# A change to a kernel

A Trainium2 kernel in raw Bass. Each change is traced through the code before it is run; then its result is given, and at the end why.

## The inputs

From the reference program:

~~~python
kernel_name = 'mk_hybrid_d1_jaxref_r8_850f54'
~~~

The reference program's inputs, by name, type and shape:

~~~text
L0_attn_a_x: float32 [2, 1024, 128]
L0_attn_a_norm_w: float32 [128]
L0_attn_a_in_w: float32 [512, 128]
L0_attn_a_in_b: float32 [512]
L0_attn_a_dwa_k: float32 [256, 1, 4]
L0_attn_a_dwa_b: float32 [256]
L0_attn_a_A: float32 [256, 16]
L0_attn_a_Bm: float32 [16, 256]
L0_attn_a_sym_k: float32 [256, 1, 9]
L0_attn_a_sym_b: float32 [256]
L0_attn_a_pw_w: float32 [256, 256]
L0_attn_a_pw_b: float32 [256]
L0_attn_a_ha_w: float32 [128, 256]
L0_attn_a_ha_b: float32 [128]
L0_attn_a_hb_w: float32 [128, 256]
L0_attn_a_hb_b: float32 [128]
L0_attn_a_fuse_w: float32 [256, 256]
L0_attn_a_fuse_b: float32 [256]
L0_attn_a_out_w: float32 [128, 256]
L0_attn_a_out_b: float32 [128]
L0_attn_b_qkv_w: float32 [384, 128]
L0_attn_b_qkv_b: float32 [384]
L0_attn_b_out_w: float32 [128, 128]
L0_attn_b_out_b: float32 [128]
L0_ffn_fast_b: float32 [16, 16]
L0_ffn_w_fc: float32 [512, 128]
L0_ffn_w_proj: float32 [128, 512]
L0_ffn_u: float32 [512, 16]
L0_ffn_v: float32 [16, 128]
L0_ffn_gate: float32 []
~~~

## The kernel

This version passes the check below. Parts that the changes do not touch are left out, as marked.

~~~python
# ... lines 1 to 8 stand in the diff
P = 128
B, L, D = 2, 1024, 128
NT = B * L // P
BT = L // P
CH = 512
NCH = B * L // CH
TC = CH // P
DI = 2 * D
KC = DI // P
DS = 16
DC = 4
KS = 9
PAD = 4
LP = L + 2 * PAD
HID = 512
KH = HID // P
RANK = 16
H, HD = 16, 8
# ... lines 27 to 73 stand in the diff
WIDE_IN = 0
IN_ORDER = [(0, 2), (0, 3), (1, 2), (1, 3), (0, 0), (0, 1), (1, 0), (1, 1)]
WIDE_Y = WIDE_IN + 4 * NCH
# ... lines 77 to 87 stand in the diff
    ctx = ExitStack()
    with ctx:
        def sb(name, shape, dt=F32):
            return ctx.enter_context(nc.sbuf_tensor(name, shape, dt))
        def sem(name):
            return ctx.enter_context(nc.semaphore(name))
# ... lines 94 to 98 left out
        bm_n = sb("bm_n", [DS, DI])
# ... lines 100 to 111 left out
        vec_n = sb("vec_n", [NVEC, P])
# ... lines 113 to 115 left out
        ident = sb("ident", [P, P])
        vcol = sb("vcol", [P, NVEC])
# ... lines 118 to 124 stand in the diff
        fc_T = sb("fc_T", [P, HID])
        z_s = sb("z_s", [RANK, HID])
        xy = sb("xy", [P, DI + DS])
# ... lines 128 to 142 left out
        xr = sb("xr", [P, NT, D])
        h = sb("h", [P, NT, D])
        hT = sb("hT", [P, B * L])
        gate = sb("gate", [P, B, KC, L])
        val = sb("val", [P, B, KC, LP])
        acc = sb("acc", [P, B, KC, L])
        us = sb("us", [P, B, LP])
        st = sb("st", [P, 4, NT, 6])
        mv = sb("mv", [P, 4, NT, 2])
        small = sb("small", [P, 4, 8, NT])
# ... lines 153 to 196 stand in the diff
        xr_coef, xr_ready = sem("xr_coef"), sem("xr_ready")
        turn_mm, turned = sem("turn_mm"), sem("turned")
        wide_mm, wide_read = sem("wide_mm"), sem("wide_read")
        tok_mm, tok_read = sem("tok_mm"), sem("tok_read")
# ... lines 201 to 214 stand in the diff
        out_dst = out.rearrange("b (i p) d -> p (b i) d", p=P)
        vectors = [(at, v.rearrange("(m p) -> m p", p=P)) for at, v in (
            (IN_B, in_b), (SYM_B, sym_b), (DWA_B, dwa_b), (PW_B, pw_b), (HA_B, ha_b), (HB_B, hb_b), (FU_B, fuse_b),
            (NORM, norm_w))]
        q_k_biases = [(at, qkv_b.rearrange("(a h w d) -> w a h d", a=1, w=3, d=HD)[w]) for at, w in ((BQ, 0), (BK, 1))]
        block = ctx.enter_context(nc.Block())
        @block.sync
        def _(sp):
# ... lines 223 to 241 left out
            sp.dma_start(gate_n[:, :], gate_d.broadcast_to([RANK, 1])).then_inc(s_w_ffn, 16)
            sp.wait_ge(pads_ready, 5)
            for b in range(B):
                sp.wait_ge(u_read, 2 * (b + 1))
                for t in range(DC):
                    at = PAD + 1 - t
# ... lines 248 to 280 stand in the diff
                sp.wait_ge(scr_done[i], STORED)
# ... lines 282 to 284 left out
            load_quad(1)
# ... lines 286 to 292 stand in the diff
                    load_quad(n + 2)
# ... lines 294 to 296 left out
                if n + 1 < NQ:
# ... lines 298 to 303 left out
        def _(pool):
# ... lines 305 to 308 left out
            for w in range(3):
                src = qkv_w.rearrange("(h w d) e -> w h d e", w=3, d=HD)[w]
# ... lines 311 to 313 left out
            pool.dma_start(ob_bc[:, :], out_b.rearrange("(a d) -> a d", a=1).broadcast_to([P, D])).then_inc(s_w_att, 16)
            src = qkv_b.rearrange("(a h w d) -> w a h d", a=1, w=3, d=HD)[2].broadcast_to([P, H, HD])
            pool.dma_start(bv_bc[:, :].rearrange("p (h d) -> p h d", d=HD), src).then_inc(s_w_att, 16)
            edges = val[:, :, :, :].rearrange("p b k l -> p (b k) l")
            pool.memset(edges[:, :, 0:PAD], 0.0).then_inc(pads_ready, 1)
            pool.memset(edges[:, :, PAD + L:LP], 0.0).then_inc(pads_ready, 1)
# ... lines 320 to 325 stand in the diff
                                   ALU.mult, ALU.add).then_inc(xr_step, 1)
            pool.wait_ge(s_w_att, 16 * 7)
            for i in range(NT):
                pool.wait_ge(xr_step, i + 1)
                pool.tensor_tensor(xr[:, i, :], xr[:, i, :], ob_bc[:, :], ALU.add).then_inc(xr_ready, 1)
            for j in range(1, KS):
                pool.wait_ge(tap_ready, j + 1)
                if j > 1:
                    pool.wait_ge(tap_added, j - 1)
# ... lines 335 to 386 stand in the diff
        @block.scalar
        def _(act):
            act.dma_start(in_n[:, :, :], in_w.rearrange("(m p) d -> p m d", p=P)).then_inc(s_w_in, 16)
            for at, v in vectors[:5]:
                act.dma_start(vec_n[at:at + v.shape[0], :], v).then_inc(s_vec, 16)
            def root(f, lo, hi, k=0):
# ... lines 393 to 397 left out
            def ev(k, dst, src, func=ACT.Copy, **kw):
                act.wait_ge(setup_mm, k)
                act.activation(dst, src, func, **kw).then_inc(setup_ev, 1)
            def flat(w):
                return w[:, :, :].rearrange("p m o -> p (m o)")
# ... lines 403 to 443 left out
            act.wait_ge(wide_read, WIDE_IN + 8 * B)
# ... lines 445 to 452 stand in the diff
            tap(2)
            ev(7, u_T[:, :], bank(6)[0:RANK, :])
            ev(8, flat(wp_T), bank(7))
            silu(0)
            tap(3)
            ev(9, xy[:, :], bank(0)[:, 0:DI + DS])
# ... lines 459 to 475 left out
            for o in range(KC):
                act.wait_ge(setup_mm, 18)
                act.activation(cb[:, o:o + 1], bank(0)[:, o:o + 1], ACT.Identity,
                               bias=vcol[:, FU_B + o:FU_B + o + 1]).then_inc(setup_ev, 1)
            silu(1)
            def stds(f, c):
                act.wait_ge(var_ready, VAR0[f] + c + 1)
                root(f, TC * c, TC * (c + 1))
            def first_parts(c):
                for w in range(2):
                    i = WIDE_QK + 2 * c + w
# ... lines 487 to 498 stand in the diff
                    act.wait_ge(wide_mm, i + 1)
                    if sq0 + n >= NR:
                        act.wait_ge(sq_ready, sq0 + n - NR + 1)
                    act.activation(relu[:, n % NR, :], bank(2 + i % 4), ACT.Relu).then_inc(wide_read, 1)
# ... lines 503 to 515 left out
            stds(2, 1)
# ... lines 517 to 556 stand in the diff
            stds(3, 2)
            turn_copy(TURN_F2 + 1)
            stds(3, 3)
            for c in range(NCH):
                rectify(c, WIDE_F2, KH * NCH)
# ... lines 562 to 564 left out
        def _(dve):
# ... lines 566 to 709 left out
            def qkv_out(c):
                tiles = slice(TC * c, TC * (c + 1))
# ... lines 712 to 721 stand in the diff
                                  bv_bc[:, :].unsqueeze(1).broadcast_to([P, TC, D]), ALU.add).then_inc(tok_read, 1)
# ... lines 723 to 737 left out
            for c in range(NCH):
# ... lines 739 to 744 left out
                chunk_stats(2, c)
# ... lines 746 to 785 stand in the diff
                for g in quads:
                    src = attn[:, GQ * b + g, TC * q:TC * (q + 1), :].rearrange("p d (j w) -> p d j w", j=QH)
                    dve.tensor_copy(dst[:, g, :, :, :], src).then_inc(attn_flat, 1)
            def projected(c):
                dve.wait_ge(ao_biased, c + 1)
# ... lines 791 to 826 stand in the diff
            norm(3, 1)
            projected(2)
            projected(3)
# ... lines 830 to 837 left out
        def _(pe):
# ... lines 839 to 897 left out
            for i, src in enumerate((hb_n, ha_n)):
                for k in range(KC):
                    at = (2 * i + k) * P
                    mm = pe.transpose(bank(2)[:, at:at + P], src[:, k * P:(k + 1) * P], ident[:, :])
            mm.then_inc(setup_mm, 1)
            for a in range(2):
                for o in range(KC):
                    at = a * DI + o * P
                    mm = pe.transpose(bank(3)[:, at:at + P], fu_n[:, o, a * P:(a + 1) * P], ident[:, :])
            mm.then_inc(setup_mm, 1)
# ... lines 908 to 915 stand in the diff
            pe.transpose(bank(5)[:, 3 * P:4 * P], ao_n[:, :], ident[:, :]).then_inc(setup_mm, 1)
            causal(1)
            pe.wait_ge(u_read, 2 * B)
            pe.wait_ge(s_w_ffn, 16 * 4)
            for m in range(KH):
                mm = pe.transpose(bank(6)[0:RANK, m * P:(m + 1) * P], u_n[:, m, :], ident[:, :])
# ... lines 922 to 1019 left out
            v(2)
# ... lines 1021 to 1125 stand in the diff
            turn_h(3, TURN_F2 + 1)
            fc(0, TURN_F2, WIDE_F2)
            for c in range(NCH):
                if c + 2 < NCH:
# ... lines 1130 to 1139 left out
def kernel(**inputs):
# ... lines 1141 to 1145 left out
    for name in _INS:
# ... lines 1147 to 1150 left out
        args.append(nc.dram_tensor(f"in_{name}", a.shape, mybir.dt.from_np(a.dtype), kind="ExternalInput").ap())
# ... lines 1152 to 1155 left out
~~~

## The check

Each version is built for the chip and then run in the instruction-level simulator with its race detector on. The run must end, and the outputs must be finite and agree with the reference within bounds. A version can fail by a data race, a semaphore race, a deadlock, NaN or inf, wrong values, a read of memory that it has not written, or a refusal by the build. The simulator fills memory that was never written with NaN and refuses most reads of bytes that still belong to an earlier tile.

## Change 1, to the kernel above

~~~diff
--- before.py
+++ after.py
@@ -1,8 +1,9 @@
+import itertools
 from contextlib import ExitStack
 import concourse.bass as bass
 from concourse import mybir
 F32 = mybir.dt.float32
-BF16 = mybir.dt.bfloat16
+F32R = mybir.dt.float32r
 ALU = mybir.AluOpType
 ACT = mybir.ActivationFunctionType
 AX = mybir.AxisListType
@@ -27,47 +28,58 @@
 QH = 4
 GQ = H // QH
 NQ = B * GQ
-PARTS = 3
-QK_ROWS = PARTS * PARTS * HD
-SHIFT_ROW = QK_ROWS
-ROWS = 96
+PARTS = 2
+RJ = 2
+HALF = 64
+SHIFT_ROW = HALF - PARTS
 NBUF = 3
+NV = 2
 VW = 32
+VPAD = 16
+VB = VPAD + VW
 EPS_LN, EPS_RMS = 1e-5, 1e-6
 SCALE = float(HD) ** -0.5
-STEPS = 2 * BT
+NI = 2 * NQ
 NR = 3
 NPB = 4
-ORDER = "emememevm"
 EBANKS = (0, 1, 3)
-E_MORE = 24
-MBANKS = (4, 5, 6, 7)
-COPY_O_AFTER = 0
-MS = ORDER.count("m")
+O_BANK = 2
+MBANKS = ((4, 5), (6, 7))
 HT = QH * TC
-NU = 2 * HT
-LEAD = 16
-MQ = 2 * (NU + 2)
-M0 = NU + LEAD
-ROW_MAX_AT = 1
-TURN_MAX_AT = 3
+NU = NI * HT
+LEAD = 8
+TURN_MAX_AT = 2
 TURN_O_AT = 2
-O_NUMBER = (TURN_O_AT * MS, (BT + TURN_O_AT) * MS + 2)
-O_NUMBER_LAST = (TURN_O_AT * MS, NU - LEAD + 2)
-O_LAST = M0 + (NQ - 1) * MQ + NU - LEAD + 3
+COPY_O_AFTER = 2
+HEADS = (2, 3, 0, 1)
+def plan():
+    e, m = itertools.count(), itertools.count()
+    exps, turned_max, units, turned_o = {}, {}, {}, {}
+    for u in range(HT + LEAD):
+        if u == HT + TURN_MAX_AT:
+            turned_max[0] = next(e)
+        units[u] = next(m)
+    for hn in range(NI):
+        for s in range(BT):
+            u = HT * (hn + 1) + LEAD + 2 * s
+            if u % HT == TURN_MAX_AT and hn + 1 < NI:
+                turned_max[hn + 1] = next(e)
+            if s == TURN_O_AT and hn % 2 == 0 and hn:
+                turned_o[hn // 2 - 1] = next(m)
+            for j in HEADS:
+                exps[hn, s, j] = next(e)
+            if u < NU:
+                units[u], units[u + 1] = next(m), next(m)
+    turned_o[NQ - 1] = next(m)
+    return exps, turned_max, units, turned_o
+E_EXP, E_TURN_MAX, M_UNIT, M_TURN_O = plan()
+PROJECT_AT = (2, 3)
+SHIFT = 16 * PARTS * 2
+LOADS = 16 * 3 * PARTS * 2
 STORED = 16 * 2 * PARTS
-NEGATED = [NU + TURN_MAX_AT]
-for n in range(NQ):
-    for half in range(2):
-        units = (half + 1) * NU - LEAD + TURN_MAX_AT * (n < NQ - 1)
-        outputs = sum(units > at * MS for at in (TURN_O_AT, BT + TURN_O_AT))
-        NEGATED.append(M0 + n * MQ + units + outputs + half)
-PROJECT_AT = (11, 12)
-SHIFT = 16 * PARTS
-assert MQ % len(MBANKS) == 0 and M0 % len(MBANKS) == 0 and MS * BT == NU and LEAD % MS == 0
-assert STEPS % NPB == 0 and QH * STEPS % len(EBANKS) == 1
 IN_B, SYM_B, DWA_B, PW_B, HA_B, HB_B, FU_B, NORM, BQ, BK = 0, 4, 6, 8, 10, 11, 12, 14, 15, 16
 NVEC = 17
+ROW_B = 2 * P + KC * DS
 TURN_MIX, TURN_F1, TURN_QKV, TURN_F2 = (NCH * i for i in range(4))
 TOK_MIX, TOK_F1, TOK_V, TOK_AO, TOK_F2 = [0, 1, 2, 3], [4, 5, 7, 9], [6, 8, 10, 11], [12, 13, 14, 15], [16, 17, 18, 19]
 VAR0 = (0, 1, 1 + NCH, 1 + 2 * NCH)
@@ -77,11 +89,10 @@
 WIDE_F1 = WIDE_Y + KC * NCH
 WIDE_QK = WIDE_F1 + KH * NCH
 WIDE_F2 = WIDE_QK + 2 * NCH
-def exp_bank(n0, e, last):
-    if not last or e < E_MORE:
-        return EBANKS[(n0 + e) % 3], 3
-    ring = [EBANKS[(n0 + E_MORE + i) % 3] for i in range(3)] + [4, 5]
-    return ring[(e - E_MORE) % 5], 3 if e < E_MORE + 5 else 5
+def e_bank(slot):
+    return EBANKS[slot % len(EBANKS)]
+def m_banks(slot):
+    return MBANKS[slot % 2]
 def build(nc, ins, out):
     x_d, norm_w, in_w, in_b, dwa_k, dwa_b, A_d, Bm_d, sym_k, sym_b, pw_w, pw_b, ha_w, ha_b, hb_w, hb_b, \
         fuse_w, fuse_b, out_w, out_b, qkv_w, qkv_b, ao_w, ao_b, fb_d, wfc_d, wproj_d, u_d, v_d, gate_d = ins
@@ -118,7 +129,8 @@
         in_T = sb("in_T", [P, 4, D])
         hh_T = sb("hh_T", [P, 4, P])
         fu_T = sb("fu_T", [P, 2, DI])
-        ob_T = sb("ob_T", [P, 2 * P + 2 * DS])
+        ob_T = sb("ob_T", [P, ROW_B + NVEC])
+        vec_p = sb("vec_p", [NVEC, P])
         att_T = sb("att_T", [P, 4, P])
         u_T = sb("u_T", [RANK, HID])
         wp_T = sb("wp_T", [P, KH, D])
@@ -153,44 +165,42 @@
         xr_c = sb("xr_c", [P, NT])
         r2_buf = acc[:, :, :, :].rearrange("p b k l -> p b (k l)").rearrange("p b (m c) -> p b m c", m=KH)
         gate_f = gate[:, :, :, :].rearrange("p b k l -> p (b k l)")
-        val_h = val[:, :, :, :].rearrange("p b k l -> p (b k l)").bitcast(BF16)
+        val_f = val[:, :, :, :].rearrange("p b k l -> p (b k l)")
         v_tok = us[:, :, :].rearrange("p b l -> p (b l)")[:, 0:NT * H * HD].rearrange("p (i d) -> p i d", i=NT)
-        qt = [sb(f"qt{r}", [ROWS, 2, QH, CH], BF16)[:, :, :, :] for r in range(NBUF - 1)]
-        kt = [sb(f"kt{r}", [ROWS, 2, QH, CH], BF16)[:, :, :, :] for r in range(NBUF - 1)]
-        for i, buf in enumerate((qt, kt)):
-            buf.append(val_h[0:ROWS, i * QH * L:(i + 1) * QH * L].rearrange("p (h j t) -> p h j t", h=2, j=QH))
-        v4 = [sb(f"v4_{r}", [P, BT, QH, VW]) for r in range(NBUF)]
-        ones_rows = xr[:, :, :].rearrange("p i d -> p (i d)").bitcast(BF16)[0:PARTS, :]
+        qt = [sb(f"qt{r}", [P, 2, RJ, CH], F32R) for r in range(NBUF)]
+        kt = [sb(f"kt{r}", [P, RJ, 2, CH], F32R) for r in range(NBUF)]
+        v4 = [val_f[:, r * BT * QH * VB:(r + 1) * BT * QH * VB].rearrange("p (t j w) -> p t j w", t=BT, j=QH)
+              for r in range(NV)]
+        ones_rows = xr[:, :, :].rearrange("p i d -> p (i d)")[0:PARTS, :]
         pexp = [gate[:, 0, :, :], gate[:, 1, :, :], acc[:, 0, :, :], acc[:, 1, :, :]]
         pexp = [b.rearrange("p k l -> p (k l)").rearrange("p (j c) -> p j c", j=QH) for b in pexp]
         o_sb = sb("o_sb", [P, CH])
-        o_rc = sb("o_rc", [P, TC, QH])
+        o_rc = sb("o_rc", [P, TC, QH, 2])
         attn = sb("attn", [P, NQ, HD, QH * BT])
         relu = gate_f[:, 0:NR * CH].rearrange("p (i c) -> p i c", i=NR)
-        qk_r = gate_f[:, NR * CH:(NR + 2) * CH].rearrange("p (w c) -> p w c", w=2)
         attn_f = attn[:, :, :, :].rearrange("p n d w -> p (n d w)")
-        qk_s = [attn_f[:, 0:PARTS * CH], gate_f[:, (NR + 2) * CH:(NR + 2 + PARTS) * CH]]
-        qk_s = [b.bitcast(BF16).rearrange("p (w i c) -> p w i c", w=2, i=PARTS) for b in qk_s]
+        qk_s = [attn_f[:, 0:2 * PARTS * CH], gate_f[:, NR * CH:(NR + 2 * PARTS) * CH]]
+        qk_s = [b.rearrange("p (w i c) -> p w i c", w=2, i=PARTS) for b in qk_s]
         u_rows = h[:, :, :].rearrange("p i d -> p (i d)").rearrange("p (b l) -> p b l", b=B)
         tap_bufs = [attn_f[:, i * CH:(i + 1) * CH] for i in range(4)]
-        mx = sb("mx", [P, 2, HT, 2])
-        mx_row = sb("mx_row", [P, HT])
+        mx = sb("mx", [P, 2, HT])
         nm = sb("nm", [HT, P])
-        nr = sb("nr", [HT, P])
-        nm_s = sb("nm_s", [HT, PARTS, P], BF16)
-        ps = [ctx.enter_context(nc.psum_tensor(f"ps{i}", [P, CH], F32)) for i in range(8)]
+        nm_s = sb("nm_s", [HT, PARTS, P])
+        ps = [ctx.enter_context(nc.psum_tensor(f"ps{i}", [P, 2 * CH], F32)) for i in range(4)]
         def bank(i):
-            return ps[i][:, :]
+            return ps[i // 2][:, i % 2 * CH:(i % 2 + 1) * CH]
+        def pair(i):
+            return ps[i // 2][:, :]
         def tap_buf(j):
             return tap_bufs[(j - 1) % 4]
-        q_scr = nc.dram_tensor("q_scr", [PARTS, GQ * HD, NCH, QH, CH], BF16, kind="Internal").ap()
-        k_scr = nc.dram_tensor("k_scr", [PARTS, GQ * HD, NCH, QH, CH], BF16, kind="Internal").ap()
+        q_scr = nc.dram_tensor("q_scr", [PARTS, B, 2, 2 * GQ * HD, RJ, CH], F32, kind="Internal").ap()
+        k_scr = nc.dram_tensor("k_scr", [PARTS, B, 2 * GQ * HD, RJ, 2, CH], F32, kind="Internal").ap()
         s_x = [sem(f"s_x{c}") for c in range(NCH)]
         s_w_in, s_w_taps, s_w_mix, s_vec = sem("s_w_in"), sem("s_w_taps"), sem("s_w_mix"), sem("s_vec")
         s_w_tern, s_w_ffn, s_w_att = sem("s_w_tern"), sem("s_w_ffn"), sem("s_w_att")
         ident_zero, ident_ready, pads_ready = sem("ident_zero"), sem("ident_ready"), sem("pads_ready")
-        consts_ready, v4_zero, v4_ones = sem("consts_ready"), sem("v4_zero"), sem("v4_ones")
-        dve_step, rc_ready, shift_step, xr_step = sem("dve_step"), sem("rc_ready"), sem("shift_step"), sem("xr_step")
+        vec_turned, consts_ready, v4_zero, v4_ones = sem("vec_turned"), sem("consts_ready"), sem("v4_zero"), sem("v4_ones")
+        dve_step, rc_ready, xr_step = sem("dve_step"), sem("rc_ready"), sem("xr_step")
         setup_mm, setup_ev, tern_ready, ua_ready = sem("setup_mm"), sem("setup_ev"), sem("tern_ready"), sem("ua_ready")
         us_in = [sem(f"us_in{b}") for b in range(B)]
         var_ready, std_ready, xn_ready = sem("var_ready"), sem("std_ready"), sem("xn_ready")
@@ -201,14 +211,13 @@
         u_mm, u_read, conv_done, silu_done = sem("u_mm"), sem("u_read"), sem("conv_done"), sem("silu_done")
         tap_ready, tap_added = sem("tap_ready"), sem("tap_added")
         sq_ready = sem("sq_ready")
-        part0_ready, part1_ready, split_ready = sem("part0_ready"), sem("part1_ready"), sem("split_ready")
+        part0_ready = sem("part0_ready")
         scr_done = [sem(f"scr_done{i}") for i in range(2)]
         qk_in = [sem(f"qk_in{r}") for r in range(NBUF)]
         shift_in, v4_ready = sem("shift_in"), sem("v4_ready")
-        exp_mm, exp_done, pv_mm = sem("exp_mm"), sem("exp_done"), sem("pv_mm")
+        e_mm, e_read, pv_mm = sem("e_mm"), sem("e_read"), sem("pv_mm")
         o_copied = sem("o_copied")
-        m_mm, m_read, rows_ready, max_step = sem("m_mm"), sem("m_read"), sem("rows_ready"), sem("max_step")
-        shift_split = sem("shift_split")
+        m_mm, m_read, nm_ready, shift_split = sem("m_mm"), sem("m_read"), sem("nm_ready"), sem("shift_split")
         attn_flat = sem("attn_flat")
         ao_biased, stored = sem("ao_biased"), sem("stored")
         x_src = x_d.rearrange("b (i p) d -> p (b i) d", p=P)
@@ -248,33 +257,42 @@
                     sp.dma_start(us[32 * t:32 * t + 32, b, at:at + L],
                                  u_rows[32 * t:32 * t + 32, b, :]).then_inc(us_in[b], 16)
             def store_parts(c):
-                for w, scr in ((0, q_scr), (1, k_scr)):
-                    sp.wait_ge(split_ready, 2 * c + w + 1)
+                b, half = divmod(c, 2)
+                for w, scr in ((0, q_scr[:, b, half, :, :, :]), (1, k_scr[:, b, :, :, half, :])):
+                    sp.wait_ge(wide_read, WIDE_QK + 2 * c + w + 1)
                     for i in range(PARTS):
-                        sp.dma_start(scr[i, :, c, :, :].rearrange("x j t -> j x t"),
+                        sp.dma_start(scr[i, :, :, :].rearrange("x j t -> (x j) t"),
                                      qk_s[c % 2][:, w, i, :]).then_inc(scr_done[c % 2], 16)
             def load_quad(n):
                 b, g = divmod(n, GQ)
-                rows = slice(g * HD, (g + 1) * HD)
-                for i in range(PARTS):
-                    at = i * PARTS * HD
-                    src = q_scr[i, rows, 2 * b:2 * b + 2, :, :].rearrange("d h j t -> d (h j t)")
-                    dst = qt[n % NBUF][at:at + PARTS * HD, :, :, :].rearrange("x h j t -> x (h j t)")
-                    sp.dma_start(dst, src.unsqueeze(1).broadcast_to([HD, PARTS, QH * L])).then_inc(qk_in[n % NBUF], 16)
-                    src = k_scr[:, rows, 2 * b:2 * b + 2, :, :].rearrange("i d h j t -> d i (h j t)")
-                    dst = kt[n % NBUF][at:at + PARTS * HD, :, :, :].rearrange("x h j t -> x (h j t)")
-                    sp.dma_start(dst, src).then_inc(qk_in[n % NBUF], 16)
+                for a in range(2):
+                    rows = slice((a * GQ + g) * HD, (a * GQ + g + 1) * HD)
+                    for i in range(PARTS):
+                        at = a * HALF + i * PARTS * HD
+                        src = k_scr[:, b, rows, :, :, :].rearrange("i d j h t -> d i (j h t)")
+                        dst = kt[n % NBUF][at:at + PARTS * HD, :, :, :].bitcast(F32)
+                        sp.dma_start(dst.rearrange("x j h t -> x (j h t)"), src).then_inc(qk_in[n % NBUF], 16)
+                        for half in range(2):
+                            src = q_scr[i, b, half, rows, :, :].rearrange("d j t -> d (j t)")
+                            dst = qt[n % NBUF][at:at + PARTS * HD, half, :, :].bitcast(F32)
+                            sp.dma_start(dst.rearrange("x j t -> x (j t)"),
+                                         src.unsqueeze(1).broadcast_to([HD, PARTS, RJ * CH])).then_inc(
+                                             qk_in[n % NBUF], 16)
             def load_shift(hn):
                 sp.wait_ge(shift_split, hn + 1)
                 n, half = divmod(hn, 2)
-                for i in range(PARTS):
-                    dst = qt[n % NBUF][SHIFT_ROW + i:SHIFT_ROW + i + 1, half, :, :]
-                    sp.dma_start(dst.rearrange("a j (k p) -> a (j k) p", p=P),
-                                 nm_s[:, i, :]).then_inc(shift_in, 16)
+                for a in range(2):
+                    for i in range(PARTS):
+                        at = a * HALF + SHIFT_ROW + i
+                        dst = qt[n % NBUF][at:at + 1, half, :, :].bitcast(F32)
+                        sp.dma_start(dst.rearrange("a j (k p) -> a (j k) p", p=P),
+                                     nm_s[a * HT // 2:(a + 1) * HT // 2, i, :]).then_inc(shift_in, 16)
             sp.wait_ge(consts_ready, 2 * NBUF + 1)
             for r in range(NBUF):
-                sp.dma_start(kt[r][SHIFT_ROW:SHIFT_ROW + PARTS, :, :, :].rearrange("i h j t -> i (h j t)"),
-                             ones_rows).then_inc(qk_in[r], 16)
+                for a in range(2):
+                    at = a * HALF + SHIFT_ROW
+                    sp.dma_start(kt[r][at:at + PARTS, :, :, :].bitcast(F32).rearrange("i j h t -> i (j h t)"),
+                                 ones_rows).then_inc(qk_in[r], 16)
             store_parts(0)
             store_parts(1)
             for i in range(2):
@@ -286,7 +304,7 @@
             load_shift(0)
             for n in range(NQ):
                 if 1 <= n and n + 2 < NQ:
-                    sp.wait_ge(exp_mm, STEPS * QH * n)
+                    sp.wait_ge(e_mm, E_EXP[2 * n - 1, BT - 1, HEADS[-1]] + 1)
                     if n + 2 == GQ:
                         for i in range(2):
                             sp.wait_ge(scr_done[i], 2 * STORED)
@@ -320,6 +338,9 @@
             pool.memset(us[:, :, :], 0.0).then_inc(pads_ready, 1)
             pool.memset(ua[:, :, :], 0.0).then_inc(pads_ready, 1)
             pool.memset(y1rep[:, :], 0.0).then_inc(pads_ready, 1)
+            pool.wait_ge(s_vec, 16 * 10)
+            pool.tensor_copy(vec_p[:, :].rearrange("n (a x j) -> n a j x", a=2, j=RJ),
+                             vec_n[:, :].rearrange("n (a j x) -> n a j x", a=2, j=RJ)).then_inc(vec_turned, 1)
             pool.wait_ge(xr_coef, 2)
             for i in range(NT):
                 pool.tensor_scalar(xr[:, i, :], x[:, i, :], xr_c[:, i:i + 1], small[:, 0, 6, i:i + 1],
@@ -335,52 +356,37 @@
                 dst = acc[:, B - 1, KC - 1, CH:L]
                 pool.tensor_tensor(dst, dst, tap_buf(j), ALU.add).then_inc(tap_added, 1)
             pool.wait_ge(tok_read, TOK_MIX[-1] + 1)
+            for r in range(NV):
+                pool.memset(v4[r][:, :, :, :], 0.0).then_inc(v4_zero, 1)
+            pool.wait_ge(v4_zero, NV)
             for r in range(NBUF):
-                pool.memset(v4[r][:, :, :, :], 0.0).then_inc(v4_zero, 1)
-            pool.wait_ge(v4_zero, NBUF)
-            for r in range(NBUF):
-                pool.memset(qt[r][64:ROWS, :, :, :].bitcast(F32), 0.0).then_inc(consts_ready, 1)
-                pool.memset(kt[r][64:ROWS, :, :, :].bitcast(F32), 0.0).then_inc(consts_ready, 1)
-            pool.wait_ge(consts_ready, 2 * NBUF)
+                pool.memset(qt[r][:, :, :, :].bitcast(F32), 0.0).then_inc(consts_ready, 1)
+                pool.memset(kt[r][:, :, :, :].bitcast(F32), 0.0).then_inc(consts_ready, 1)
             pool.memset(ones_rows, 1.0).then_inc(consts_ready, 1)
-            pool.wait_ge(consts_ready, 2 * NBUF + 1)
-            for r in range(NBUF):
-                pool.memset(v4[r][:, :, :, HD:HD + 1], 1.0).then_inc(v4_ones, 1)
-            pool.wait_ge(v4_ones, NBUF)
+            for r in range(NV):
+                pool.memset(v4[r][:, :, :, VPAD + HD:VPAD + HD + 1], 1.0).then_inc(v4_ones, 1)
+            pool.wait_ge(v4_ones, NV)
             for c in range(NCH):
                 tiles = slice(TC * c, TC * (c + 1))
                 pool.wait_ge(xn_ready, NCH * 2 + c + 1)
                 pool.tensor_tensor(x[:, tiles, :], x[:, tiles, :],
                                    aob_bc[:, :].unsqueeze(1).broadcast_to([P, TC, D]), ALU.add).then_inc(ao_biased, 1)
-                for w in range(2):
-                    pool.wait_ge(part1_ready, 2 * c + w + 1)
-                    parts = qk_s[c % 2][:, w, :, :]
-                    pool.tensor_tensor(parts[:, 2, :], qk_r[:, w, :], parts[:, 1, :],
-                                       ALU.subtract).then_inc(split_ready, 1)
             pool.wait_ge(tok_read, TOK_V[-1] + 1)
             def quad_v(n):
                 b, g = divmod(n, GQ)
-                if n >= NBUF:
-                    pool.wait_ge(pv_mm, STEPS * (n - NBUF + 1))
+                if n >= NV:
+                    pool.wait_ge(pv_mm, 2 * BT * (n - NV + 1))
                 src = v_tok[:, b * BT:(b + 1) * BT, :].rearrange("p c (j g d) -> p g c j d", g=GQ, d=HD)
-                pool.tensor_copy(v4[n % NBUF][:, :, :, 0:HD], src[:, g, :, :, :]).then_inc(v4_ready, 1)
+                pool.tensor_copy(v4[n % NV][:, :, :, VPAD:VPAD + HD], src[:, g, :, :, :]).then_inc(v4_ready, 1)
             def split_shift(hn):
-                pool.wait_ge(m_read, NEGATED[hn] + 1)
-                if hn:
-                    pool.wait_ge(shift_in, hn * SHIFT)
-                pool.tensor_copy(nm_s[:, 0, :], nm[:, :]).then_inc(shift_step, 1)
-                pool.wait_ge(shift_step, hn * 3 + 1)
-                pool.tensor_tensor(nr[:, :], nm[:, :], nm_s[:, 0, :], ALU.subtract).then_inc(shift_step, 1)
-                pool.wait_ge(shift_step, hn * 3 + 2)
-                pool.tensor_copy(nm_s[:, 1, :], nr[:, :]).then_inc(shift_step, 1)
-                pool.wait_ge(shift_step, hn * 3 + 3)
-                pool.tensor_tensor(nm_s[:, 2, :], nr[:, :], nm_s[:, 1, :], ALU.subtract).then_inc(shift_split, 1)
-            for n in range(NBUF):
-                quad_v(n)
+                pool.wait_ge(nm_ready, hn + 1)
+                pool.tensor_tensor(nm_s[:, 1, :], nm[:, :], nm_s[:, 0, :], ALU.subtract).then_inc(shift_split, 1)
+            quad_v(0)
+            quad_v(1)
             split_shift(0)
             for n in range(NQ):
-                if 1 <= n and n + 2 < NQ:
-                    quad_v(n + 2)
+                if 1 <= n and n + 1 < NQ:
+                    quad_v(n + 1)
                 split_shift(2 * n + 1)
                 if n + 1 < NQ:
                     split_shift(2 * n + 2)
@@ -445,8 +451,12 @@
             causal_out(0)
             ev(3, flat(hh_T), bank(2))
             ev(4, flat(fu_T), bank(3))
-            ev(5, ob_T[:, :], bank(4)[:, 0:2 * P + 2 * DS])
-            ev(6, flat(att_T), bank(5))
+            ev(5, ob_T[:, :], bank(4)[:, 0:ROW_B + NVEC])
+            for w in range(2):
+                act.wait_ge(setup_mm, 6)
+                act.activation(att_T[:, w, :].rearrange("p (a x j) -> p a j x", a=2, j=RJ),
+                               bank(5)[:, w * P:(w + 1) * P].rearrange("p (a j x) -> p a j x", a=2, j=RJ), ACT.Copy)
+            ev(6, flat(att_T)[:, 2 * P:4 * P], bank(5)[:, 2 * P:4 * P])
             tap(0)
             tap(1)
             causal_out(1)
@@ -487,12 +497,8 @@
                     act.wait_ge(wide_mm, i + 1)
                     if c >= 2:
                         act.wait_ge(scr_done[c % 2], STORED * (c // 2))
-                    act.activation(qk_s[c % 2][:, w, 0, :], bank(2 + i % 4), ACT.Identity,
-                                   bias=vcol[:, BQ + w:BQ + w + 1]).then_inc(part0_ready, 1)
-            def second_parts(c):
-                for w in range(2):
-                    act.wait_ge(wide_read, WIDE_QK + 2 * c + w + 1)
-                    act.activation(qk_s[c % 2][:, w, 1, :], qk_r[:, w, :], ACT.Copy).then_inc(part1_ready, 1)
+                    act.activation(qk_s[c % 2][:, w, 0, :].bitcast(F32R), bank(2 + i % 4), ACT.Identity,
+                                   bias=ob_T[:, ROW_B + BQ + w:ROW_B + BQ + w + 1]).then_inc(part0_ready, 1)
             def rectify(c, wide0, sq0):
                 for m in range(KH):
                     i, n = wide0 + KH * c + m, KH * c + m
@@ -517,40 +523,44 @@
             rectify(3, WIDE_F1, 0)
             first_parts(0)
             turn_copy(TURN_QKV + 1)
-            second_parts(0)
             stds(2, 2)
             first_parts(1)
-            second_parts(1)
             stds(2, 3)
             turn_copy(TURN_QKV + 2)
             first_parts(2)
             turn_copy(TURN_QKV + 3)
-            second_parts(2)
             first_parts(3)
-            second_parts(3)
-            def copy_o(hn, turned_at):
-                act.wait_ge(pv_mm, hn * BT + BT)
-                if turned_at is not None:
-                    act.wait_ge(m_mm, turned_at)
-                act.activation(o_sb[:, :], bank(2), ACT.Copy).then_inc(o_copied, 1)
-            def quad(n0, trip, first, last):
-                n = trip * NBUF + n0
-                for s in range(STEPS):
-                    if not (first and s < NPB):
-                        act.wait_ge(pv_mm, n * STEPS + (s - NPB + 1))
-                    for j in range(QH):
-                        act.wait_ge(exp_mm, n * (STEPS * QH) + (s * QH + j + 1))
-                        act.activation(pexp[s % NPB][:, j, :], bank(exp_bank(n0, s * QH + j, last)[0]), ACT.Exp,
-                                       scale=SCALE).then_inc(exp_done, 1)
-                        if s == 1 and j == COPY_O_AFTER and not first:
-                            copy_o(n * 2 - 1, n * MQ + (M0 - MQ + O_NUMBER[1] + 1))
-                        if s == BT + 1 and j == COPY_O_AFTER:
-                            copy_o(n * 2, None if first else n * MQ + (M0 + O_NUMBER[0] + 1))
-            quad(0, 0, True, False)
-            for n in range(1, NQ - 1):
-                quad(n, 0, False, False)
-            quad(NQ - 1, 0, False, True)
-            copy_o(2 * NQ - 1, M0 + (NQ - 1) * MQ + O_NUMBER_LAST[1] + 1)
+            def negate(hn):
+                act.wait_ge(e_mm, E_TURN_MAX[hn] + 1)
+                if hn:
+                    act.wait_ge(shift_in, hn * SHIFT)
+                src = bank(e_bank(E_TURN_MAX[hn]))[0:HT, 0:P]
+                act.activation(nm[:, :], src, ACT.Copy, scale=-1.0)
+                act.activation(nm_s[:, 0, :].bitcast(F32R), src, ACT.Copy, scale=-1.0).then_inc(e_read, 1)
+                act.wait_ge(e_read, E_TURN_MAX[hn] + 1)
+                act.sem_inc(nm_ready, 1)
+            def copy_o(n):
+                act.wait_ge(pv_mm, (n + 1) * 2 * BT)
+                if n:
+                    act.wait_ge(m_mm, M_TURN_O[n - 1] + 1)
+                act.activation(o_sb[:, :], bank(O_BANK), ACT.Copy).then_inc(o_copied, 1)
+            negate(0)
+            for hn in range(NI):
+                n, half = divmod(hn, 2)
+                for s in range(BT):
+                    step = hn * BT + s
+                    if (LEAD + 2 * s) % HT == TURN_MAX_AT and hn + 1 < NI:
+                        negate(hn + 1)
+                    if step >= NPB:
+                        act.wait_ge(pv_mm, step - NPB + 1)
+                    for at, j in enumerate(HEADS):
+                        slot = E_EXP[hn, s, j]
+                        act.wait_ge(e_mm, slot + 1)
+                        act.activation(pexp[step % NPB][:, j, :], bank(e_bank(slot)), ACT.Exp,
+                                       scale=SCALE).then_inc(e_read, 1)
+                        if n and half == 0 and s == 0 and at == COPY_O_AFTER:
+                            copy_o(n - 1)
+            copy_o(NQ - 1)
             stds(3, 0)
             stds(3, 1)
             turn_copy(TURN_F2)
@@ -712,10 +722,8 @@
                 for w in range(2):
                     i = WIDE_QK + 2 * c + w
                     dve.wait_ge(part0_ready, 2 * c + w + 1)
-                    if c:
-                        dve.wait_ge(split_ready, 2 * (c - 1) + w + 1)
-                    dve.scalar_tensor_tensor(out=qk_r[:, w, :], in0=bank(2 + i % 4),
-                                             scalar=vcol[:, BQ + w:BQ + w + 1], in1=qk_s[c % 2][:, w, 0, :],
+                    dve.scalar_tensor_tensor(out=qk_s[c % 2][:, w, 1, :].bitcast(F32R), in0=bank(2 + i % 4),
+                                             scalar=ob_T[:, ROW_B + BQ + w:ROW_B + BQ + w + 1], in1=qk_s[c % 2][:, w, 0, :],
                                              op0=ALU.add, op1=ALU.subtract).then_inc(wide_read, 1)
                 dve.wait_ge(tok_mm, TOK_V[c] + 1)
                 dve.tensor_tensor(v_tok[:, tiles, :], bank(6 + TOK_V[c] % 2).rearrange("p (i d) -> p i d", d=D),
@@ -746,40 +754,25 @@
                 norm(2, c)
             qkv_out(2)
             qkv_out(3)
-            def unit_max(half, u, i, k):
-                dve.wait_ge(m_mm, i + 1)
-                dve.tensor_reduce(mx[:, half, u // 2, u % 2:u % 2 + 1], bank(MBANKS[k % 4]), AX.X,
-                                  ALU.max).then_inc(m_read, 1)
-            def row_max(half, i):
-                dve.wait_ge(m_read, i)
-                dve.tensor_tensor(mx_row[:, :], mx[:, half, :, 0], mx[:, half, :, 1], ALU.max).then_inc(rows_ready, 1)
-            def negate(hn, i, k):
-                dve.wait_ge(m_mm, i + 1)
-                if not isinstance(hn, int) or hn >= 1:
-                    dve.wait_ge(shift_split, hn)
-                dve.tensor_scalar(nm[:, :], bank(MBANKS[k % 4])[0:HT, 0:P], -1.0, None,
-                                  ALU.mult).then_inc(m_read, 1)
-            def norm_o(n, half, i, k):
-                dve.wait_ge(m_read, i)
-                dve.wait_ge(m_mm, i + 1)
-                o = bank(MBANKS[k % 4]).rearrange("p (c j w) -> p c j w", c=TC, j=QH)
-                dve.reciprocal(o_rc[:, :, :], o[:, :, :, HD]).then_inc(rc_ready, 1)
-                dve.wait_ge(rc_ready, n * 2 + (half + 1))
-                quad_out = attn[:, n, :, :] if isinstance(n, int) else attn[:, bass.ds(n, 1), :, :].rearrange(
-                    "p a d w -> p (a d) w")
-                dst = quad_out.rearrange("p d (j c) -> p c j d", j=QH)[:, TC * half:TC * (half + 1), :, :]
-                dve.tensor_tensor(dst, o[:, :, :, 0:HD], o_rc[:, :, :].unsqueeze(3).broadcast_to([P, TC, QH, HD]),
-                                  ALU.mult).then_inc(m_read, 1)
-            def maxima(hn, half, u, i, k, exist):
-                if u == ROW_MAX_AT:
-                    row_max(1 - half, i - u if exist else i)
-                if u == TURN_MAX_AT:
-                    negate(hn - 1, i, k)
-                    i, k = i + 1, k + 1
-                if exist:
-                    unit_max(half, u, i, k)
-                    k = k + 1
-                return k
+            def unit_max(u):
+                item, x = divmod(u, HT)
+                c, jj, a = x // 4, x // 2 % 2, x % 2
+                lo, _ = m_banks(M_UNIT[u])
+                if x == 0 and item >= 2:
+                    dve.wait_ge(e_mm, E_TURN_MAX[item - 2] + 1)
+                dve.wait_ge(m_mm, M_UNIT[u] + 1)
+                at = (2 * a + jj) * TC + c
+                dve.tensor_reduce(mx[:, item % 2, at:at + 1], pair(lo), AX.X, ALU.max).then_inc(m_read, 1)
+            def norm_o(n):
+                dve.wait_ge(m_mm, M_TURN_O[n] + 1)
+                o = bank(m_banks(M_TURN_O[n])[0]).rearrange("p (c j f w) -> p c j f w", c=TC, j=QH, f=2)
+                dve.reciprocal(o_rc[:, :, :, :], o[:, :, :, :, HD]).then_inc(rc_ready, 1)
+                dve.wait_ge(rc_ready, n + 1)
+                dst = attn[:, n, :, :].rearrange("p d (j c) -> p c j d", j=QH)
+                for f in range(2):
+                    ins = dve.tensor_tensor(dst[:, TC * f:TC * (f + 1), :, :], o[:, :, :, f, 0:HD],
+                                            o_rc[:, :, :, f].unsqueeze(3).broadcast_to([P, TC, QH, HD]), ALU.mult)
+                ins.then_inc(m_read, 1)
             def flatten(c, quads):
                 b, q = divmod(c, 2)
                 dst = h[:, TC * c:TC * (c + 1), :].rearrange("p d (j g w) -> p g d j w", j=QH, g=GQ)
@@ -791,36 +784,18 @@
                 take_tokens(TOK_AO, c)
                 dve.wait_ge(tok_read, TOK_AO[c] + 1)
                 chunk_stats(3, c)
-            def quad(n, first, last):
-                base = n * MQ + M0
-                k = 1 if first else 0
-                for s in range(STEPS):
-                    half = s // BT
-                    if s % BT == TURN_O_AT and not (first and half == 0):
-                        norm_o(n if half else n - 1, 1 - half, base + k, k)
-                        k += 1
-                        if last and half:
-                            projected(0)
-                            projected(1)
-                    if last and s == BT:
-                        dve.wait_ge(m_read, base + k)
-                        for c, quads in ((0, range(GQ)), (1, range(GQ)), (2, range(GQ - 1)), (3, range(GQ - 1))):
-                            flatten(c, quads)
-                    for m in range(MS):
-                        h, u = divmod(NU + LEAD + s * MS + m, NU)
-                        if not (last and h > 2):
-                            k = maxima(n * 2 + h, h % 2, u, base + k, k, not (last and h == 2))
             for u in range(NU):
-                unit_max(0, u, u, u)
-            k = NU
-            for u in range(LEAD):
-                k = maxima(1, 1, u, k, k, True)
-            quad(0, True, False)
-            for n in range(1, NQ - 1):
-                quad(n, False, False)
-            quad(NQ - 1, False, True)
-            norm_o(NQ - 1, 1, O_LAST, O_LAST)
-            dve.wait_ge(m_read, O_LAST + 1)
+                n, at = divmod(u, 2 * HT)
+                if at == 2 * HT - TURN_O_AT * 2 and n:
+                    norm_o(n - 1)
+                unit_max(u)
+            dve.wait_ge(m_read, M_TURN_O[NQ - 2] + 1)
+            for c, quads in ((0, range(GQ)), (1, range(GQ)), (2, range(GQ - 1)), (3, range(GQ - 1))):
+                flatten(c, quads)
+            projected(0)
+            projected(1)
+            norm_o(NQ - 1)
+            dve.wait_ge(m_read, M_TURN_O[NQ - 1] + 1)
             flatten(2, [GQ - 1])
             flatten(3, [GQ - 1])
             norm(3, 0)
@@ -908,8 +883,9 @@
             for k in range(KC):
                 pe.transpose(bank(4)[:, k * P:(k + 1) * P], ow_n[:, k * P:(k + 1) * P], ident[:, :])
                 at = 2 * P + k * DS
-                mm = pe.transpose(bank(4)[:, at:at + DS], bm_n[:, k * P:(k + 1) * P], ident[0:DS, 0:DS])
-            mm.then_inc(setup_mm, 1)
+                pe.transpose(bank(4)[:, at:at + DS], bm_n[:, k * P:(k + 1) * P], ident[0:DS, 0:DS])
+            pe.wait_ge(vec_turned, 1)
+            pe.transpose(bank(4)[:, ROW_B:ROW_B + NVEC], vec_p[:, :], ident[0:NVEC, 0:NVEC]).then_inc(setup_mm, 1)
             pe.wait_ge(s_w_att, 16 * 7)
             for w in range(3):
                 pe.transpose(bank(5)[:, w * P:(w + 1) * P], qkv_n[:, w, :], ident[:, :])
@@ -1021,105 +997,100 @@
             turn_h(2, TURN_QKV + 3)
             qk(3)
             v(3)
-            def m_free(i):
-                if not isinstance(i, int) or i >= len(MBANKS):
-                    pe.wait_ge(m_read, i - (len(MBANKS) - 1))
-            def max_mm(r, half, u, i, k):
-                (j, c), keys = divmod(u // 2, TC), u % 2
-                m_free(i)
-                pe.matmul(bank(MBANKS[k % 4]), qt[r][0:QK_ROWS, half, j, c * P:(c + 1) * P],
-                          kt[r][0:QK_ROWS, keys, j, :], start=True, stop=True).then_inc(m_mm, 1)
-            def turn_max(hn, i, k):
-                pe.wait_ge(rows_ready, hn + 1)
-                m_free(i)
-                pe.transpose(bank(MBANKS[k % 4])[0:HT, 0:P], mx_row[:, :], ident[:, :]).then_inc(m_mm, 1)
-            def turn_o(hn, i, k):
-                pe.wait_ge(o_copied, hn + 1)
-                m_free(i)
+            def max_unit(u):
+                slot = M_UNIT[u]
+                if u % (2 * HT) == 0:
+                    pe.wait_ge(qk_in[u // (2 * HT) % NBUF], loads(u // (2 * HT)))
+                if slot >= len(MBANKS):
+                    pe.wait_ge(m_read, slot - 1)
+            def max_mm(u, keys):
+                (n, half), x = divmod(u // HT, 2), u % HT
+                c, jj, a = x // 4, x // 2 % 2, x % 2
+                rows, r = slice(a * HALF, a * HALF + SHIFT_ROW), n % NBUF
+                mm = pe.matmul(bank(m_banks(M_UNIT[u])[keys]), qt[r][rows, half, jj, c * P:(c + 1) * P],
+                               kt[r][rows, jj, keys, :], start=True, stop=True)
+                if keys:
+                    mm.then_inc(m_mm, 1)
+            def e_free(slot):
+                if slot >= len(EBANKS):
+                    pe.wait_ge(e_read, slot - len(EBANKS) + 1)
+            def exp_mm(hn, s, j):
+                (n, half), slot = divmod(hn, 2), E_EXP[hn, s, j]
+                a, jj = divmod(j, 2)
+                rows, r = slice(a * HALF, (a + 1) * HALF), n % NBUF
+                e_free(slot)
+                pe.matmul(bank(e_bank(slot)), kt[r][rows, jj, s // TC, s % TC * P:(s % TC + 1) * P],
+                          qt[r][rows, half, jj, :], start=True, stop=True).then_inc(e_mm, 1)
+            def turn_max(hn):
+                slot = E_TURN_MAX[hn]
+                pe.wait_ge(m_read, M_UNIT[HT * hn + HT - 1] + 1)
+                e_free(slot)
+                pe.transpose(bank(e_bank(slot))[0:HT, 0:P], mx[:, hn % 2, :], ident[:, :]).then_inc(e_mm, 1)
+            def turn_o(n):
+                slot = M_TURN_O[n]
+                pe.wait_ge(o_copied, n + 1)
+                pe.wait_ge(m_read, slot - 1)
                 for t in range(TC):
-                    mm = pe.transpose(bank(MBANKS[k % 4])[:, t * P:(t + 1) * P], o_sb[:, t * P:(t + 1) * P],
+                    mm = pe.transpose(bank(m_banks(slot)[0])[:, t * P:(t + 1) * P], o_sb[:, t * P:(t + 1) * P],
                                       ident[:, :])
                 mm.then_inc(m_mm, 1)
-            def pv(r, n, s):
-                pe.wait_ge(exp_done, n * (STEPS * QH) + QH * (s + 1))
-                if s == 0:
+            def pv(step, part):
+                hn, s = divmod(step, BT)
+                n, half = divmod(hn, 2)
+                if part == 0:
+                    pe.wait_ge(e_read, E_EXP[hn, s, HEADS[-1]] + 1)
+                first, last = (half, s) == (0, 0), (half, s) == (1, BT - 1)
+                if first and part == 0:
                     pe.wait_ge(v4_ready, n + 1)
-                hn = n * 2 + s // BT
-                if s % BT == 0 and not (isinstance(n, int) and hn == 0):
-                    pe.wait_ge(o_copied, hn)
+                    if n:
+                        pe.wait_ge(o_copied, n)
+                lo, cols = VPAD * (1 - half), slice(part * CH // 2, (part + 1) * CH // 2)
                 for j in range(QH):
-                    mm = pe.matmul(bank(2)[VW * j:VW * (j + 1), :], v4[r][:, s % BT, j, :], pexp[s % NPB][:, j, :],
-                                   start=(s % BT == 0), stop=(s % BT == BT - 1), tile_position=(0, VW * j))
-                mm.then_inc(pv_mm, 1)
-            def loads(n0, trip):
-                return (trip + n0 // NBUF + 1) * (16 * 2 * PARTS) + 16
+                    mm = pe.matmul(bank(O_BANK)[VW * j:VW * (j + 1), cols], v4[n % NV][:, s, j, lo:lo + VW],
+                                   pexp[step % NPB][:, j, cols], start=first and part == 0, stop=last,
+                                   tile_position=(0, VW * j))
+                if part:
+                    mm.then_inc(pv_mm, 1)
+            def loads(n):
+                return (n // NBUF + 1) * LOADS + 32
             def project(c):
                 pe.wait_ge(attn_flat, (GQ, 2 * GQ, 4 * GQ - 1, 4 * GQ)[c])
                 tokens(TOK_AO[c], lambda t: [(h[:, TC * c + t, :], att_T[:, 3, :])])
-            def quad(n0, trip, first, last):
-                n = trip * NBUF + n0
-                r, nxt, prev = n0 % NBUF, (n0 + 1) % NBUF, (n0 - 1) % NBUF
-                base = n * MQ + M0
-                k = 1 if first else 0
-                for s in range(STEPS):
-                    half, tile = divmod(s, BT)
-                    j = 0
-                    if tile == 0:
-                        pe.wait_ge(shift_in, (n * 2 + half) * SHIFT + SHIFT)
-                    if tile == TURN_O_AT and not (first and half == 0):
-                        turn_o(n * 2 + half - 1, base + k, k)
-                        k += 1
-                    if last and s * QH == E_MORE:
-                        pe.wait_ge(m_read, base + k)
-                    if last and s in PROJECT_AT:
-                        pe.wait_ge(m_read, base + k)
-                        project(PROJECT_AT.index(s))
-                    for at, kind in enumerate(ORDER):
-                        if kind == "e":
-                            e = s * QH + j
-                            at_bank, behind = exp_bank(n0, e, last)
-                            if not first or e >= behind:
-                                pe.wait_ge(exp_done, n * (STEPS * QH) + (e - behind + 1))
-                            keys = kt[r][:, tile // TC, j, tile % TC * P:(tile % TC + 1) * P]
-                            pe.matmul(bank(at_bank), keys,
-                                      qt[r][:, half, j, :], start=True, stop=True).then_inc(exp_mm, 1)
-                            j += 1
-                        elif kind == "v" and s % 2 == 0 and s:
-                            pv(r, n, s - 2)
-                            pv(r, n, s - 1)
-                        elif kind == "v" and s == 0 and not first:
-                            pv(prev, n - 1, STEPS - 2)
-                            pv(prev, n - 1, STEPS - 1)
-                        elif kind == "m":
-                            h, u = divmod(NU + LEAD + s * MS + ORDER[:at].count("m"), NU)
-                            if u == TURN_MAX_AT and not (last and h > 2):
-                                turn_max(n * 2 + h - 1, base + k, k)
-                                k += 1
-                            if last and h >= 2:
-                                continue
-                            if h == 2 and u == 0:
-                                pe.wait_ge(qk_in[nxt], loads(n0 + 1, trip))
-                            max_mm(nxt if h >= 2 else r, h % 2, u, base + k, k)
-                            k += 1
             pe.wait_ge(turned, TURN_QKV + NCH)
             pe.wait_ge(wide_read, WIDE_QK + 2 * NCH)
             pe.wait_ge(tok_read, TOK_V[-1] + 1)
-            pe.wait_ge(qk_in[0], loads(0, 0))
-            k = 0
-            for u in range(NU + LEAD):
-                if u == NU + TURN_MAX_AT:
-                    turn_max(0, k, k)
-                    k += 1
-                max_mm(0, u // NU, u % NU, k, k)
-                k += 1
-            quad(0, 0, True, False)
-            for n in range(1, NQ - 1):
-                quad(n, 0, False, False)
-            quad(NQ - 1, 0, False, True)
-            pv((NQ - 1) % NBUF, NQ - 1, STEPS - 2)
-            pv((NQ - 1) % NBUF, NQ - 1, STEPS - 1)
+            for u in range(HT + LEAD):
+                if u == HT + TURN_MAX_AT:
+                    turn_max(0)
+                max_unit(u)
+                max_mm(u, 0)
+                max_mm(u, 1)
+            for hn in range(NI):
+                n, half = divmod(hn, 2)
+                pe.wait_ge(shift_in, (hn + 1) * SHIFT)
+                for s in range(BT):
+                    step, u = hn * BT + s, HT * (hn + 1) + LEAD + 2 * s
+                    if u % HT == TURN_MAX_AT and hn + 1 < NI:
+                        turn_max(hn + 1)
+                    if s == TURN_O_AT and half == 0 and n:
+                        turn_o(n - 1)
+                    if hn == NI - 1 and s in PROJECT_AT:
+                        pe.wait_ge(m_read, M_UNIT[NU - 1] + 1)
+                        project(PROJECT_AT.index(s))
+                    for part in range(2):
+                        if u < NU:
+                            max_unit(u + part)
+                            max_mm(u + part, 0)
+                        exp_mm(hn, s, HEADS[2 * part])
+                        exp_mm(hn, s, HEADS[2 * part + 1])
+                        if u < NU:
+                            max_mm(u + part, 1)
+                        if step:
+                            pv(step - 1, part)
+            for part in range(2):
+                pv(NI * BT - 1, part)
             pe.wait_ge(tok_read, TOK_AO[1] + 1)
-            turn_o(2 * NQ - 1, O_LAST, O_LAST)
+            turn_o(NQ - 1)
             project(2)
             turn_h(3, TURN_F2)
             project(3)
~~~

### Trace

1. Hunks, in order.
- Constants: `PARTS = 2`, `HALF = 64`, `SHIFT_ROW = 62`, `NV = 2`, `VB = 48`, `NI = 16`, `HT = 16`, `NU = 256`, `LEAD = 8`. `plan()` numbers the E and M slots.
- Buffers: `qt`/`kt` become three F32R buffers. `v4` moves into `val`, `qk_s` is F32 in `attn` and `gate`, PSUM becomes four double-bank tensors, and `vec_p` and a wider `ob_T` are added.
- SP: `store_parts`, `load_quad`, `load_shift`, the ones rows and the reload wait.
- Pool: `vec_p`, memsets, `quad_v`, a one-instruction `split_shift`.
- ACT: permuted `att_T`, `first_parts`, `negate`, `copy_o`, the exp loop.
- DVE: second part of q/k, `unit_max`, `norm_o`, the tail.
- PE: bias transpose, `max_mm`, `exp_mm`, `turn_max`, `turn_o`, `pv`, the main loop.

2. Channel order. Heads are channel (j g d) with j = 2a+jj. `att_T` writes `(a x j)` from `(a j x)`, with x = 32 = g*8+d, so the position is a*64+2x+jj. `store_parts` reads partitions as `(x j)` with x = (a*GQ+g)*HD+d, and `load_quad` slices `(a * GQ + g) * HD`; these agree. The bias takes the same permutation in `vec_p`. Pool waits `s_vec` 160: eight `vectors` plus two `q_k_biases` give ten loads. `vec_turned` precedes the transpose into columns 288..304 of bank 4, and `ob_T` has 288+17 columns. Each row of `vec_n` belongs to one of those vectors.

3. Row contents. k rows are d*2+i for all parts i; q block i repeats each d twice, so rows 0..31 carry all four part products. Rows 32..61 are zeroed by the full memsets, and rows 62 and 63 hold ones (kt) and the shift (qt). `max_mm` uses 62 rows from 0 or 64, `exp_mm` all 64. Loads: 2*2*3 = 12 DMAs = 192 = `LOADS`, plus 32 for the ones, as in `loads(n)`. `ones_rows` is [2, 2048], equal to RJ*2*CH.

4. Does the second part race? ACT writes part 0 and increments `part0_ready`; DVE waits for it, writes part 1 and increments `wide_read`; SP waits for that. For c ≥ 2 ACT waited for `scr_done` = 64*(c//2), and four stores make 64. DVE inherits this through `part0_ready`. Closed.

5. E slots. `turned_max[0]` is 0. In each `hn`, (8+2s)%16 = 2 at s = 5 gives a turn slot before that step's exps. PE and ACT both use s = 5, and hn = 15 has none. PE waits `e_read` ≥ slot-2 on three banks, matching the slot three earlier. Only ACT increments `e_read`, once per slot.

6. M slots. The prologue takes 0..23. At hn = 2n, s = 2, n ≥ 1, a `turn_o` slot precedes units 32n+28 and 32n+29. DVE calls `norm_o(n - 1)` when `at == 28`, so its order matches. For n = 7, u = 252 < 256. The last slot is 256+7 = 263, bank 6. PE waits `m_read` ≥ slot-1, so the user two slots back has been read.

7. The `mx` reuse. Item 2 starts at u = 32 and waits `E_TURN_MAX[0] + 1`; `turn_max(0)` was issued at u = 18 after `m_read` ≥ 16. At hn = 14, `turn_max(15)` comes after all units. Closed.

8. Shift chain. `negate(hn)` waits `shift_in` hn*64; four DMAs per `load_shift` make 64. It writes `nm` and `nm_s[:, 0]`, waits for its own `e_read`, then increments `nm_ready`. Pool writes part 1 and increments `shift_split`, after which SP loads. Row (2a+jj)*4+c matches slices 8a..8a+8. Part 1 is stored as plain F32; rounding it inside the matmul costs only a residual's low bits, equally for all keys, so softmax is unaffected.

9. Deadlock at quad boundaries. At hn = 2, s = 0, ACT stops after its third exp in `copy_o(0)` for `pv_mm` ≥ 16. PE must issue the fourth exp first: it needs the slot three back, already read. Then `pv(15, 1)` raises the count. `pv(16, 0)` at s = 1 waits `o_copied` 1. Pool's `quad_v(2)` waits `pv_mm` 16 before `split_shift(3)`; hn = 2 needs only `split_shift(2)`, already issued in the previous trip. The middle case n = 4 is the same, with 64 and `split_shift(8)`. No cycle.

10. Does starting only part 0 lose columns 256..511? The Trainium skill's PSUM page says `first_mm` clears bits over the whole bank on the written quadrants, and a later matmul without it overwrites where bits are clear. Part 1 follows part 0 for every j, so it overwrites and later adds. Half 0 uses columns 16..47 (output rows 0..8 live, rest zero), half 1 columns 0..31 (rows 16..24). `norm_o` views f = 2, w = 16 with the denominator at 8. Starting only part 0 loses no columns.

11. `v4` in `val`: 2*8*4*48 = 3072 of 4128 floats. Pool waits for the last mix tokens, which depend on all of `val`. Zero, ones and v columns are ordered by `v4_zero` and `v4_ones`; reuse waits `pv_mm` 16*(n-1).

12. `qk_s[1]` is `gate_f[1536:3584]` and now overlaps head 3 of `pexp[0]`, written at step 0. Could the c = 3 store still be reading? That exp needs `shift_in` 64 from `load_shift(0)`. The lines placing `store_parts(3)` are left out, so the exact edge cannot be formed. `qk_s[0]` over `attn` is likewise written only after the later shift loads, by `norm_o(0)` at hn = 2. A residual risk, with no violation shown.

13. Tail. At hn = 15, s = 2 PE waits `M_UNIT[255] + 1` and `attn_flat` 4. DVE reaches the flattens after `norm_o(6)`, so no cycle. `turn_o(7)` in bank 6 waits for `TOK_AO[1]` to be read; `project(2)` waits `attn_flat` 15 = 14+1, after `norm_o(7)`. Closed.

14. Operands and space. GpSimd touches only SBUF; each matmul stays in one bank; DVE takes one PSUM input in each instruction. SBUF: +49152 for `qt`/`kt`, −32768 for the old pair, −12288 for `v4`, and about +200 of small tensors, so near +4.3 KB per partition. The total is left out. `sem_inc` and F32R operands fed by F32 DMAs and memsets remain builder questions.

15. Weighing. No printed line yields a definite fault. The riskiest new access is the split accumulation in bank 2, where `start=first and part == 0` with the whole-bank clear keeps columns 256..511; next is the `pexp[0]` overlap. The forecast is that the version passes.

Verdict before the run: it passes the check (chance of passing: 70 in 100).

### Result

The version failed with a data race.

~~~text
RaceCondition: Single-core race (core 0)
WRITE(gate) without proper synchronization with prior op READ(gate) that updates scr_done1 to 80, but this WRITE only waited on scr_done1 >= 64. The prior op is SDMA packets on HWDGE queue of SP (qSPDynamicHW) engines 0,1,2,3,4,5,6,7,8,9,10,11,12,13,14,15 (#62 on engine 0).
Prior Instruction I-127 :  SP DMACopy wait:S[wide_read]>=47 out=[dt.float32@q_scr_set+196608:[[512, 128], [1, 512]]] in=[dt.float32@gate_set+1536:[[4096, 128], [1, 512]]] queue=qSPDynamicHW mode=Copy oob_is_err=True cce_op=AluOpType.bypass single_packet=False ant_dge_precooked=True  update:S[scr_done1]+=16
Current Instruction I-711 : ACT Activation wait:S[e_mm]>=3 out=[dt.float32@gate_set+1536:[[4096, 128], [1, 512]]] in=[dt.float32@ps1_set+512:[[1024, 128], [1, 512]], 0, 0.3535533905932738, 0] func=ActivationFunctionType.Exp  update:S[e_read]++1
~~~

## Why change 1 failed

Another version passed the same check. Against the failing version:

~~~diff
--- before.py
+++ after.py
@@ -545,6 +545,8 @@
                     act.wait_ge(m_mm, M_TURN_O[n - 1] + 1)
                 act.activation(o_sb[:, :], bank(O_BANK), ACT.Copy).then_inc(o_copied, 1)
             negate(0)
+            for i in range(2):
+                act.wait_ge(scr_done[i], 2 * STORED)
             for hn in range(NI):
                 n, half = divmod(hn, 2)
                 for s in range(BT):
@@ -1047,7 +1049,7 @@
                 lo, cols = VPAD * (1 - half), slice(part * CH // 2, (part + 1) * CH // 2)
                 for j in range(QH):
                     mm = pe.matmul(bank(O_BANK)[VW * j:VW * (j + 1), cols], v4[n % NV][:, s, j, lo:lo + VW],
-                                   pexp[step % NPB][:, j, cols], start=first and part == 0, stop=last,
+                                   pexp[step % NPB][:, j, cols], start=first and part == 0, stop=last and part == 1,
                                    tile_position=(0, VW * j))
                 if part:
                     mm.then_inc(pv_mm, 1)
~~~

`qk_s[1]` is now `gate_f[NR * CH:(NR + 2 * PARTS) * CH]`, floats 1536 to 3584. `pexp[0]` is `gate[:, 0, :, :]`, so head 3 occupies 1536 to 2048. At step 0 `HEADS` puts head 3 in slot 2, hence `wait:S[e_mm]>=3` on I-711.

I-127 is the c = 3 store of q, part 0: `wide_read` 47 = 40+6+1, with `scr_done1` going from 64 to 80. ACT's last wait there, in `first_parts(3)`, is `STORED * (c // 2)` = 64. It covers the c = 1 stores only.

The other path runs through `shift_in`. Each load now moves eight rows of `nm_s`; by the Trainium skill's rule for k that uses eight engines, while the store uses 16. The DMA page says completion is not FIFO, so such a load proves nothing about the other eight. The old load moved all 16 rows, which likely protected the old overlap of `qk_s[1]` with `pexp[1]`, if the store was issued first (left out).

The repair's two waits for `2 * STORED` = 128 before the first exp cure it. The changed `stop` adds no wait, so it has no bearing on this race. On a chip the Exp could overwrite q before it is stored, since no wait holds it until the whole store has read its source; how often was not measured.

The trace in hindsight. Step 12 found the exact overlap, "head 3 of `pexp[0]`, written at step 0", and then let it go as "A residual risk, with no violation shown". It assumed that the place of `store_parts(3)` might supply an edge. The printed code shows that it cannot do so by queue position: `load_shift` sends slices of `HT // 2` = 8 rows, whose completion does not cover a 16-engine store. The only printed wait for `2 * STORED` is SP's at `n + 2 == GQ`, far after step 0, and ACT's own wait stops at 64.

The same step let `qk_s[0]` over `attn` rest on "the later shift loads". Those are eight-row loads too, and `norm_o(0)` comes before SP's wait. No message shows that pair; in the passing version the wait on `scr_done[0]` precedes every `copy_o`, and so every `norm_o`.

Step 15 ranked the overlap second, below the split accumulation, although step 12 had found no line that closes the overlap. Its "No printed line yields a definite fault" fails for the same reason: the printed ACT wait of 64, the overlap and the eight-row loads together make the fault that the message reports.

To carry over. When a buffer that a DMA still reads is laid over a later output, find the writer's wait for that DMA's full semaphore count. A later DMA on the same queue covers it only on the engines that the later one uses, so recount k when its row count changes.
